# A change to a kernel

A Trainium2 kernel in raw Bass. Each change is traced through the code before it is run; then its result is given, and at the end why.

## The inputs

From the reference program:

~~~python
kernel_name = 'mk_sandwich_d1_jaxref_r4_343e3b'
_drawn_inputs = setup_inputs
def setup_inputs(seed: int=0):
    np.random.seed(seed)
    _w = jnp.asarray
    def _L0_attn_setup():
        import jax, jax.numpy as jnp
        import numpy as np
        H = 16
        G = 4
        THETA = 10000.0
        def _rope(x, cos, sin):
            x0 = x[..., ::2]
            x1 = x[..., 1::2]
            r0 = x0 * cos - x1 * sin
            r1 = x0 * sin + x1 * cos
            return jnp.stack([r0, r1], axis=-1).reshape(x.shape)
        key = jax.random.key(seed)
        ks = jax.random.split(key, 5)
        B, S, D = (2, 512, 256)
        return {'x': jax.random.normal(ks[0], (B, S, D), jnp.float32), 'Wq': jax.random.normal(ks[1], (D, D), jnp.float32) * 0.02, 'Wk': jax.random.normal(ks[2], (D, D // G), jnp.float32) * 0.02, 'Wv': jax.random.normal(ks[3], (D, D // G), jnp.float32) * 0.02, 'Wo': jax.random.normal(ks[4], (D, D), jnp.float32) * 0.02}
    _L0_attn_in = _L0_attn_setup()
    def _L0_ffn_setup():
        import jax, jax.numpy as jnp
        import numpy as np
        THRESH_FACTOR = 0.7
        def ternary_quantize(w):
            delta = THRESH_FACTOR * jnp.mean(jnp.abs(w))
            return jnp.where(w > delta, 1.0, jnp.where(w < -delta, -1.0, 0.0)).astype(w.dtype)
        key = jax.random.key(seed)
        k1, k2, k3 = jax.random.split(key, 3)
        B, S, D_IN, D_OUT = (8, 1024, 256, 256)
        inp = {'input': jax.random.normal(k1, (B, S, D_IN), dtype=jnp.float32), 'weight': jax.random.normal(k2, (D_OUT, D_IN), dtype=jnp.float32) * (1.0 / np.sqrt(D_IN)), 'alpha': jnp.ones((1,), dtype=jnp.float32), 'bias': jax.random.normal(k3, (D_OUT,), dtype=jnp.float32) * (1.0 / np.sqrt(D_IN))}
        return inp
    _L0_ffn_in = _L0_ffn_setup()
    _d = {'L0_attn_x': _L0_attn_in['x'], 'L0_attn_Wq': _L0_attn_in['Wq'], 'L0_attn_Wk': _L0_attn_in['Wk'], 'L0_attn_Wv': _L0_attn_in['Wv'], 'L0_attn_Wo': _L0_attn_in['Wo'], 'L0_ffn_weight': _L0_ffn_in['weight'], 'L0_ffn_alpha': _L0_ffn_in['alpha'], 'L0_ffn_bias': _L0_ffn_in['bias']}
    _x0 = _d['L0_attn_x']
    _d['L0_attn_x'] = jax.random.normal(jax.random.fold_in(jax.random.key(seed), 1), (8, 1024, 256), dtype=_x0.dtype)
    del _x0
    return _d
def setup_inputs(seed=0):
    import zlib
    import numpy as np
    out = dict(_drawn_inputs(seed))
    spreads = {}
    factors = {'L0_attn_Wq': 3.738, 'L0_attn_Wk': 3.697, 'L0_ffn_bias': 8.0}
    for name, (base, spread) in spreads.items():
        noise = np.random.default_rng([zlib.crc32(name.encode()), seed]).standard_normal(out[name].shape)
        drawn = base * np.exp(spread * noise) if base else spread * noise
        out[name] = jnp.asarray(drawn.astype(out[name].dtype))
    for name, factor in factors.items():
        out[name] = (out[name] * factor).astype(out[name].dtype)
    return out
~~~

## The kernel

This version passes the check below. Parts that the changes do not touch are left out, as marked.

~~~python
import concourse.bass as bass
from concourse import mybir
from contextlib import ExitStack
F32 = mybir.dt.float32
F16 = mybir.dt.float16
I32 = mybir.dt.int32
ALU = mybir.AluOpType
ACT = mybir.ActivationFunctionType
AX = mybir.AxisListType
P = 128
B, S, D = 8, 1024, 256
H, HKV = 16, 4
G = H // HKV
HD = D // H
NPAIR = HD // 2
HALF = S // 2
KT = S // P
ST = HALF // P
# ... lines 19 to 34 left out
KVP = G // 2
# ... lines 36 to 38 left out
LAG = 2
# ... lines 40 to 44 left out
FOLD = 2 * G * HALF // P
# ... lines 46 to 93 left out
class Half:
    def __init__(self, b, qc, scores=True, maxima=STEPS, turned=range(1, HKV + 1), pro=None, pro1=None,
                 epi=None, late=None, rot=None, base=0, first=0, steps=STEPS, load_x=None, mom=None, normed=None, flush=True):
# ... lines 97 to 103 left out
        self.base = base
# ... lines 105 to 123 left out
        self.last = self.alone and epi is not None
# ... lines 125 to 162 left out
    def ring_free(self, n):
        return self.base + n - RING + 1
    def done(self, *job):
        return self.base + self.place[job] + 1
def sandwich_kernel(nc, x, wq, wk, wv, wo, wf, alpha, bias, rope_q, rope_k, out):
    ctx = ExitStack()
    with ctx:
        def sb(name, shape, dt):
            return ctx.enter_context(nc.sbuf_tensor(name, shape, dt))
        def sem(name):
            return ctx.enter_context(nc.semaphore(name))
# ... lines 174 to 179 left out
        probs = sb("probs", [P, PSLOTS, G, HALF], F32)
# ... lines 181 to 183 left out
        row_max = sb("row_max", [P, 2, G * ST], F32)
        max_parts = sb("max_parts", [P, 2, 2, MROWS, KVP * ST], F16)
        max_rows = sb("max_rows", [MROWS * G * ST, 2, P], F16)
# ... lines 187 to 192 left out
        cs_q = sb("cs_q", [P, 2, S], F32)
        cs_k = sb("cs_k", [P, 2, HALF], F32)
        heads = sb("heads", [P, 2, HALF], F32)
        pairs = sb("pairs", [P, DT, HALF], F32)
        sums = sb("sums", [P, DT, FOLD], F32)
        inv_sums = sb("inv_sums", [P, DT, FOLD], F32)
        inv_rows = sb("inv_rows", [P, DT, HALF], F32)
        inv_dram = nc.dram_tensor("inv_sums_dram", (DT, 2 * G, HALF), F32, kind="Internal").ap()
        attnT = sb("attnT", [P, DT, HALF], F32)
        actT = sb("actT", [P, DT, HALF], F32)
        act_parts = sb("act_parts", [P, 2, DT, HALF], F16)
        act = sb("act", [P, ST, D], F32)
        res = sb("res", [P, ST, D], F32)
        wq_in = sb("wq_in", [P, DT, D], F32)
        wk_in = sb("wk_in", [P, DT, HKV * HD], F32)
        wv_sb = sb("wv_sb", [P, DT, HKV * HD], F32)
        wq_sb = sb("wq_sb", [P, DT, 2, NPAIR, 2, NPH], F32)
        wk_sb = sb("wk_sb", [P, DT, 2, NPAIR, HKV], F32)
        wq_parts = sb("wq_parts", [P, 2, DT, 2, P], F16)
        wk_parts = sb("wk_parts", [P, 2, DT, 2, NPAIR * HKV], F16)
        wo_sb = sb("wo_sb", [P, DT, D], F32)
        wo_parts = sb("wo_parts", [P, 2, DT, D], F16)
        attn_parts = sb("attn_parts", [P, 2, DT, HALF], F16)
        wf_in = sb("wf_in", [P, DT, D], F32)
        wf_tern = sb("wf_tern", [P, DT, D], F32)
        wf_neg = sb("wf_neg", [P, DT, D], F32)
        wfT = sb("wfT", [P, DT, D], F16)
        bias_sb = sb("bias_sb", [P, D], F32)
        alpha_sb = sb("alpha_sb", [P, 1], F32)
        alpha_unit = sb("alpha_unit", [P, 1], F32)
        abs_sum = sb("abs_sum", [P, 1], F32)
        delta = sb("delta", [P, 2], F32)
        ones = sb("ones", [P, P], F32)
        ident = sb("ident", [P, P], F32)
        ident_h = sb("ident_h", [P, P], F16)
        norms = sb("norms", [P, 2], F32)
        units = sb("scale_units", [P, 2], F32)
        scales = sb("scales", [P, 2], F32)
        exp_unit = sb("exp_unit", [P, 1], F32)
        out_norms = sb("out_norms", [P, 2], F32)
        out_units = sb("out_units", [P, 2], F32)
        out_scales = sb("out_scales", [P, 2], F32)
        out_unscale = sb("out_unscale", [P, 1], F32)
        m_half = sb("m_half", [P, KT], F32)
        def stats(name, n):
            return (sb(f"{name}_bn", [P, n, 6], F32), sb(f"{name}_mv", [P, n, 2], F32),
                    sb(f"{name}_nm", [P, n], F32), sb(f"{name}_ve", [P, n], F32),
                    sb(f"{name}_rs", [P, n], F32), sem(f"{name}_joined"))
        st_x, st_a, st_y, st_f = stats("sx", KT), stats("sa", ST), stats("sy", ST), stats("sf", ST)
        ring = ctx.enter_context(nc.psum_tensor("ring", [P, RING, 512], F32))
        smax = ctx.enter_context(nc.psum_tensor("smax", [P, 2, 2, 512], F32))
# ... lines 244 to 250 stand in the diff
        pick_k = probs[:, 2, 1, 0:HALF // 2].bitcast(F16).rearrange("p (a b m) -> p a b m", a=2, b=2)
        w_loaded = sem("w_loaded")
        proj_loaded = sem("proj_loaded")
        late_loaded = sem("late_loaded")
        consts = sem("consts")
        w_cols = sem("w_cols")
        w_high = sem("w_high")
        w_parted = sem("w_parted")
        x_high = sem("x_high")
        x_parted = sem("x_parted")
        w_prep = sem("w_prep")
        squared = sem("squared")
        summed = sem("summed")
        normed = sem("normed")
        rooted = sem("rooted")
        scaled = sem("scaled")
        abs_done = sem("abs_done")
        alpha_scaled = sem("alpha_scaled")
        x_loaded = sem("x_loaded")
        x_first = [sem(f"x_first{n}") for n in range(KT // XT_TILES)]
        res_loaded = sem("res_loaded")
        ring_full = sem("ring_full")
        ring_read = sem("ring_read")
        max_full = sem("max_full")
        max_read = sem("max_read")
        max_split = sem("max_split")
        max_loaded = sem("max_loaded")
        pv_step = sem("pv_step")
        heads_read = sem("heads_read")
        heads_moved = sem("heads_moved")
        inverted = sem("inverted")
        inv_stored = sem("inv_stored")
        inv_spread = sem("inv_spread")
        sums_folded = sem("sums_folded")
        sums_inverted = sem("sums_inverted")
        last_picked = sem("last_picked")
        last_paired = sem("last_paired")
        pick_made = sem("pick_made")
        inverses_out = sem("inverses_out")
        tile_scaled = sem("tile_scaled")
        v_ready = sem("v_ready")
        x_mom = sem("x_mom")
        a_mom = sem("a_mom")
        y_mom = sem("y_mom")
        f_mom = sem("f_mom")
        x_norm = sem("x_norm")
        a_norm = sem("a_norm")
        y_added = sem("y_added")
        y_norm = sem("y_norm")
        f_norm = sem("f_norm")
        act_part = sem("act_part")
# ... lines 302 to 328 left out
        def schedule(half, eng, prepare=None):
# ... lines 330 to 334 left out
            h = Half(0, 0, scores=False, turned=(0,), base=at, first=-LEAD, steps=0,
# ... lines 336 to 338 left out
            h = Half(0, 0, pro=1, mom=1, normed=1, load_x=2, base=at, flush=False)
            half(h)
            at += h.count
            for b in range(B - 2):
                h = Half(b, 1, pro1=b + 1, epi=(b, 0), late=(b - 1, 1) if b > 0 else None, rot=(b + 1, 0),
                         base=at, normed=b + 2)
                half(h)
                at += h.count
                h = Half(b + 1, 0, pro=b + 2, epi=(b, 1), late=(b, 0), rot=(b + 1, 1),
                         base=at, load_x=b + 3 if b + 3 < B else None,
# ... lines 349 to 351 left out
            h = Half(B - 2, 1, pro1=LAST, epi=(B - 2, 0), late=(B - 3, 1), rot=(LAST, 0), base=at)
            half(h)
            at += h.count
            h = Half(LAST, 0, epi=(B - 2, 1), late=(B - 2, 0), rot=(LAST, 1), base=at)
            half(h)
            at += h.count
            h = Half(LAST, 1, epi=(LAST, 0), late=(B - 2, 1), maxima=STEPS - LEAD, turned=range(1, HKV), base=at)
            half(h)
            at += h.count
            h = Half(B, 0, scores=False, maxima=0, turned=(), epi=(LAST, 1), late=(LAST, 0), base=at)
# ... lines 362 to 367 left out
        def join(eng, st, n, mom, nth):
# ... lines 369 to 375 left out
            eng.tensor_scalar(nm[:, :], mv[:, :, 0], -0.5, None, ALU.mult).then_inc(joined, 1)
            eng.tensor_scalar(ve[:, :], ve[:, :], 1.0 / D, EPS, ALU.mult, ALU.add).then_inc(joined, 1)
            eng.tensor_scalar(mv[:, :, 1], mv[:, :, 1], 0.5, None, ALU.mult).then_inc(joined, 1)
            eng.wait_ge(joined, at + 6)
            eng.tensor_tensor(mv[:, :, 1], mv[:, :, 1], mv[:, :, 1], ALU.mult).then_inc(joined, 1)
# ... lines 381 to 383 left out
        def normalise(eng, dst, src, st, tiles, norm, nth, per):
            _, _, nm, _, rs, _ = st
            eng.wait_ge(norm, RAISED + nth * per + 1)
            for t in tiles:
                eng.tensor_scalar(dst[:, t, :], src[:, t, :], nm[:, t:t + 1], rs[:, t:t + 1],
                                  ALU.add, ALU.mult).then_inc(norm, 1)
        def rotate_first_k(eng, mul, out):
            own, other = rot_in[:, 0, 0, :], rot_in[:, 0, 1, :]
            eng.wait_ge(k_swapped, 4 * 16)
            eng.tensor_tensor(mul[:, 0, :], own, cs_k[:, 0, :], ALU.mult).then_inc(rot_step, 1)
            eng.tensor_tensor(mul[:, 1, :], other, cs_k[:, 1, :], ALU.mult).then_inc(rot_step, 1)
            eng.wait_ge(rot_step, 2)
            eng.tensor_tensor(out, mul[:, 0, :], mul[:, 1, :], ALU.add).then_inc(rot_step, 1)
        def rotate_first_q(eng, h, r, op, done):
# ... lines 398 to 400 left out
            eng.wait_ge(ring_read, h.done("Q", 0, 1, 1))
            eng.tensor_tensor(rot_mul[:, 2 * r, :], even, cs[:, r, :], ALU.mult).then_inc(done, 1)
            eng.tensor_tensor(rot_mul[:, 2 * r + 1, :], odd, cs[:, 1 - r, :], ALU.mult).then_inc(done, 1)
            eng.wait_ge(done, 2)
            eng.tensor_tensor(rot_out[:, r, :], rot_mul[:, 2 * r, :], rot_mul[:, 2 * r + 1, :], op).then_inc(done, 1)
        def rotate_k(eng, h):
# ... lines 407 to 409 left out
            eng.tensor_tensor(rot_mul[:, 0, :], own, cs_k[:, 0, :], ALU.mult).then_inc(rot_step, 1)
            eng.tensor_tensor(rot_mul[:, 1, :], other, cs_k[:, 1, :], ALU.mult).then_inc(rot_step, 1)
# ... lines 412 to 415 left out
        def rotate_q(eng, h, row, a):
# ... lines 417 to 419 left out
            eng.wait_ge(ring_read, h.base)
            at_least(eng, rot_step, before)
            eng.tensor_tensor(rot_mul[:, 0, :], even, cs[:, 0, :], ALU.mult).then_inc(rot_step, 1)
            eng.tensor_tensor(rot_mul[:, 1, :], odd, cs[:, 1, :], ALU.mult).then_inc(rot_step, 1)
            eng.tensor_tensor(rot_mul[:, 2, :], even, cs[:, 1, :], ALU.mult).then_inc(rot_step, 1)
            eng.tensor_tensor(rot_mul[:, 3, :], odd, cs[:, 0, :], ALU.mult).then_inc(rot_step, 1)
# ... lines 426 to 447 left out
        def split_x(eng, h, n):
# ... lines 449 to 452 left out
            eng.wait_ge(ring_read, h.done("XT", dt, c))
            eng.wait_ge(ring_full, h.base)
# ... lines 455 to 473 left out
        def split_act(eng, h, nth, dt):
            eng.wait_ge(ring_read, h.done("HT", dt))
# ... lines 476 to 479 left out
        def add_bias(eng, h, tiles):
            for t in tiles:
                eng.wait_ge(ring_read, h.done("FF", t, 1) if h.alone else h.done("FF", t // 2 * 2, 2))
# ... lines 483 to 492 left out
        def scale_heads(eng, h, pair):
            eng.wait_ge(inv_spread, (h.pair0 + pair + 1) * 16)
            if pair < 0:
                eng.wait_ge(ring_full, h.base)
            elif h.epi is not None:
                eng.wait_ge(ring_full, h.done("WO", ST - 1, 1))
            eng.tensor_tensor(attnT[:, pair % DT, :], pairs[:, pair % DT, :], inv_rows[:, pair % DT, :], ALU.mult)\
# ... lines 500 to 521 left out
        def between(eng, h, s):
            if s in SCALED and (h.scores if SCALED[s] >= 0 else h.flush and not h.last):
# ... lines 524 to 555 left out
        def _(eng):
# ... lines 557 to 597 left out
            def swap_k(h):
                eng.wait_ge(ring_read, h.done("K"))
# ... lines 600 to 629 left out
            def spread_inverses(h, pair):
                at_least(eng, divided, h.pair0 + pair)
                eng.wait_ge(inv_stored, (h.pair0 + pair + 1) * 16)
                eng.dma_start(inv_rows[:, pair % DT, :],
                              inv_dram[pair % DT, :, :].unsqueeze(1).broadcast_to([2 * G, HD, HALF]))\
                   .then_inc(inv_spread, 16)
            def half(h):
                if h.load_x is not None and h.pro is None:
                    eng.wait_ge(ring_full, h.base)
                    load_x(h.load_x)
                if h.scores or h.flush:
                    eng.wait_ge(ring_full, h.base)
                if h.scores and h.qc == 0 and h.flush:
                    take_k(h.b, HKV - 1)
                for s in h.steps:
                    if s % KT == LAG and ((s > LAG and h.scores) or (s == LAG and h.flush and not h.last)):
# ... lines 646 to 656 left out
                    if s in INVERT and (h.scores if INVERT[s] >= 0 else h.flush and not h.last):
# ... lines 658 to 664 left out
                    if h.turns(s):
                        nxt = h.qc * HKV + s // KT + 1
                        qc, g = nxt // HKV % 2, nxt % HKV
                        eng.wait_ge(ring_read, h.done("MT", s // KT))
# ... lines 669 to 672 left out
                    if s in SPREAD and (h.scores if SPREAD[s] >= 0 else h.flush and not h.last):
                        spread_inverses(h, SPREAD[s])
                    if h.scores and h.qc == 1 and s % KT == 0 and s > 0 and h.b is not LAST:
                        eng.wait_ge(ring_full, h.done("ST", s - 1, G - 1))
# ... lines 677 to 693 left out
                elif h.pro1 is not None and not h.scores:
# ... lines 695 to 698 left out
        def _(eng):
# ... lines 700 to 704 left out
            for m in (ident, ident_h):
                eng.affine_select(out=m[:, :], in_=m[:, :], compare_op=ALU.not_equal, fill=1.0, base=0,
# ... lines 707 to 712 left out
            def make_picks():
# ... lines 714 to 728 left out
                eng.tensor_copy(pick_rows, ident[:, :].rearrange("p (c j r) -> p c j r", c=ST, j=G)[:, :, :, 0:1]
                                .broadcast_to([P, ST, G, HD])).then_inc(pick_made, 1)
            def square_out():
                eng.wait_ge(late_loaded, 4 * 16)
                eng.wait_ge(proj_loaded, 3 * 16)
                eng.tensor_tensor(attnT[:, :, 0:D], wo_sb[:, :, :], wo_sb[:, :, :], ALU.mult).then_inc(out_squared, 1)
                eng.tensor_tensor(actT[:, :, 0:HKV * HD], wv_sb[:, :, :], wv_sb[:, :, :], ALU.mult).then_inc(out_squared, 1)
# ... lines 736 to 744 left out
            def root_out():
# ... lines 746 to 750 left out
                eng.tensor_scalar(out_units[:, :], out_units[:, :], ENTRY_MOST, None, ALU.mult).then_inc(out_rooted, 1)
            def part_out():
                eng.tensor_scalar(wo_sb[:, :, :], wo_sb[:, :, :], out_scales[:, 0:1], None, ALU.mult).then_inc(wo_scaled, 1)
# ... lines 754 to 758 left out
            def take_v(h, b, g):
                eng.tensor_scalar(v_cols[:, g, :, :].rearrange("p k (c v) -> p k c v", v=2)[:, :, :, 0],
                                  v_next[:, :, g * HD:(g + 1) * HD], out_scales[:, 1:2], None, ALU.mult).then_inc(v_ready, 1)
            def half(h):
                for s in h.steps:
# ... lines 764 to 769 left out
                    if h.lead and s == PART_OUT:
                        eng.wait_ge(out_scaled, 1)
                        eng.wait_ge(ring_read, h.base)
# ... lines 773 to 778 left out
                    if h.scores and h.qc == 1 and s in V_TAKEN and h.b is not LAST:
                        eng.wait_ge(ring_read, h.done("VN"))
# ... lines 781 to 793 left out
        def _(eng):
# ... lines 795 to 802 left out
            def key_rows():
                eng.wait_ge(consts, CONSTS)
                for a in range(2):
                    eng.wait_ge(rows_full, a + 1)
                    for at in (0, SIDE):
                        eng.activation(k_rows[at:at + KROWS, 0, a * HALF:(a + 1) * HALF],
                                       smax[at:at + KROWS, 1, a, :], ACT.Copy).then_inc(k_loaded[0], 8)
            def query_rows():
                for slot in range(KVP):
                    eng.wait_ge(rows_full, 2 + slot + 1)
                    eng.activation(q_rows[0:SIDE + KROWS, 0, slot, :], smax[0:SIDE + KROWS, 0, slot, :], ACT.Copy)\
                       .then_inc(q_made, 1)
            def move(dst, src, unit=1.0):
                eng.activation(dst, src, ACT.Copy, scale=unit).then_inc(ring_read, 1)
            def columns(part):
                return (part[0] * HALF // 2, (part[0] + 1) * HALF // 2) if part else (0, HALF)
            def half(h):
                n = 0
                for s in h.steps:
# ... lines 822 to 827 left out
                    if h.last and s == LAG:
# ... lines 829 to 833 left out
                    for i, j in enumerate(JORDER):
                        if i == 2 and (s + LEAD) % KT == 0 and h.first < s <= h.maxima:
                            high_max(h, (s + LEAD) // KT - 1)
                        if h.scores:
                            eng.wait_ge(ring_full, h.done("ST", s, j))
                            eng.activation(probs[:, s % PSLOTS, j, :], ring[:, (h.base + n) % RING, :], ACT.Exp,
                                           scale=score_unit).then_inc(ring_read, 1)
                            n += 1
                        n = copy_jobs(h, h.jobs_behind(s, i), n)
            def high_max(h, g):
                nth, par = h.group0 + g, g % 2
                eng.wait_ge(max_read, (nth + 1) * G * ST)
                if h.scores:
                    eng.wait_ge(ring_full, h.done("MT", g - 3) if g >= 3 else h.base)
                rows = row_max[:, par, :].rearrange("p (r n) -> p r n", r=2)
                eng.activation(max_parts[:, par, :, 0, :], rows, ACT.Copy, scale=1.0 / ROW_UNIT).then_inc(max_split, 1)
            def copy_jobs(h, jobs, n):
                for job in jobs:
                    kind, a = job[0], job[1:]
                    src = ring[:, (h.base + n) % RING, :]
                    eng.wait_ge(ring_full, h.done(*job))
                    if kind == "MT":
                        par = (a[0] + 1) % 2
                        at_least(eng, max_loaded, (h.group0 + a[0]) * 32)
                        move(max_rows[:, par, :], src[0:MROWS * G * ST, 0:P // 2].bitcast(F16))
                    elif kind == "XT":
                        at_least(eng, x_parted, (h.pro - 1) * len(XT_JOBS))
                        move(xT[:, a[0], a[1] * HALF:(a[1] + 1) * HALF], src, X_UNIT)
                    elif kind == "K":
# ... lines 863 to 866 left out
                    elif kind == "Q":
# ... lines 868 to 871 left out
                    elif kind == "VT":
                        move(vT[:, :], src, 1.0 / X_UNIT)
                    elif kind == "VN":
# ... lines 875 to 877 left out
                    elif kind == "V":
# ... lines 879 to 881 left out
                    elif kind == "WT":
                        move(wfT[:, :, :].rearrange("p t n -> p (t n)"), src)
                    elif kind == "HT":
                        eng.activation(actT[:, a[0], :], src, ACT.Copy, scale=ACT_UNIT).then_inc(ring_read, 1)
                    elif kind == "WO":
# ... lines 887 to 889 left out
                    elif kind == "FF":
                        eng.activation(act[:, a[0]:a[0] + a[1], :].rearrange("p t n -> p (t n)"), src[:, 0:a[1] * D],
                                       ACT.Copy, scale=alpha_unit[:, 0:1])\
                           .then_inc(ring_read, 1)
# ... lines 894 to 896 left out
                nth = h.group0 + g
                eng.wait_ge(pv_step, (nth + 1) * KT)
                at_least(eng, heads_moved, (nth - 1) * 32)
                eng.activation(heads[:, g % 2, :], pv[:, :], ACT.Copy).then_inc(heads_read, 1)
            schedule(half, eng, prepare)
        @block.tensor
        def _(eng):
            eng.wait_ge(consts, CONSTS_FIRST)
            def warm(n):
                for _ in range(n):
                    eng.matmul(smax[:, 0, 0, 0:P], ident[:, :], ident[:, :], start=True, stop=True)
            warm(WARM)
            eng.wait_ge(squared, 2)
            for dt in range(DT):
                eng.matmul(smax[:, 1, 0, 0:D], ones[:, :], wf_tern[:, dt, :], start=(dt == 0), stop=(dt == DT - 1))
            for dt in range(DT):
                mm = eng.matmul(smax[:, 1, 1, 0:HKV * HD], ones[:, :], wf_neg[:, dt, 0:HKV * HD],
                                start=(dt == 0), stop=(dt == DT - 1))
            mm.then_inc(summed, 1)
            warm(WARM_BEHIND)
            eng.wait_ge(consts, CONSTS)
            def prepare(at):
                eng.wait_ge(ring_read, at)
            def maxima(h, g, part, side, c):
                nth = h.group0 + g
                at = h.qc * HKV + g
                qc, kv, row = at // HKV % 2, at % HKV, h.b + at // NGROUP
                if part == 0 and side == 1 and c == 0:
                    if h.scores or kv > 0:
                        eng.wait_ge(q_loaded[qc], (row + 1) * 16 * 2)
                    else:
                        eng.wait_ge(q_made, 1)
                    eng.wait_ge(k_loaded[kv], (row + 1) * 16 * 2)
                if part == 0 and side == 0 and c == 0 and not h.scores and kv == 0:
                    eng.wait_ge(q_made, 2)
                unit = 2 * part + 1 - side
                if c == 0:
                    at_least(eng, max_read, nth * G * ST + unit - 1)
                jp, qt = part // ST, part % ST
                at, to = side * SIDE, side * SIDE + KROWS
                mm = eng.matmul(smax[:, side, c, :],
                                q_rows[at:to, qc, kv * KVP + jp, qt * P:(qt + 1) * P],
                                k_rows[at:to, kv, c * 512:(c + 1) * 512], start=True, stop=True)
                if c == 1:
                    mm.then_inc(max_full, 1)
            def values(h, s, first, last):
                step = h.group0 * KT + s
                g, kt = s // KT % HKV, s % KT
                if first == 0:
                    if kt == 0:
                        at_least(eng, heads_read, h.group0 + s // KT)
                        if h.qc == 0:
# ... lines 949 to 954 stand in the diff
                for j in range(G):
                    mm = eng.matmul(pv[j * VCOLS:(j + 1) * VCOLS, cols], v_cols[:, g, kt, :],
                                    probs[:, s % PSLOTS, j, cols], start=(kt == 0 and first == 0),
                                    stop=(kt == KT - 1), skip_group_check=True)
                if last == 2:
                    mm.then_inc(pv_step, 1)
            def half(h):
                n = 0
                for s in h.steps:
                    g, kt = s // KT, s % KT
                    mg, mkt = (s + LEAD) // KT, (s + LEAD) % KT
                    parts = h.values_at(s) if (h.scores and s >= LAG) or (h.flush and s < LAG) else {}
                    if h.alone and h.pro is not None and s == KEY_ROWS:
                        key_rows()
                    if h.alone and h.pro is not None and s == QUERY_ROWS:
                        query_rows()
                    if h.last and s == 0:
# ... lines 972 to 983 stand in the diff
                        if s < h.maxima:
                            maxima(h, mg, mkt, 1 - i // 2, i % 2)
                        if h.lead and i % 2 == 1 and s < 2 - LEAD:
                            sum_out((s + LEAD) * 2 + i // 2)
                        if h.scores:
                            if i == 0 and kt == 0:
                                eng.wait_ge(max_loaded, (h.group0 + g + 1) * 32)
                            at_least(eng, ring_read, h.ring_free(n))
                            at, to = j % 2 * SIDE, j % 2 * SIDE + SROWS
                            eng.matmul(ring[:, (h.base + n) % RING, :],
                                       k_rows[at:to, g, kt * P:(kt + 1) * P],
                                       q_rows[at:to, h.qc, g * KVP + j // 2, :], start=True, stop=True)\
                               .then_inc(ring_full, 1)
                            n += 1
                        if i == 1:
                            n = projections(h, h.jobs_behind(s, i), n)
                        if i in parts:
                            values(h, s - LAG, *parts[i])
                        if i != 1:
                            n = projections(h, h.jobs_behind(s, i), n)
            def key_rows():
                eng.wait_ge(picks_made, 2 + 4 * NBLK)
                eng.wait_ge(parts_step, split_at(0, "K") + 2)
                for a in range(2):
                    for part in range(2):
                        mm = eng.matmul(smax[0:SIDE + KROWS, 1, a, :], pick_k[:, a, part, 0:SIDE + KROWS],
                                        k_parts[:, part, :], start=(part == 0), stop=(part == 1))
                    mm.then_inc(rows_full, 1)
            def query_rows():
                eng.wait_ge(parts_step, split_at(0, "Q0") + 2)
                for slot in range(KVP):
                    for part in range(2):
                        for e in range(2):
                            mm = eng.matmul(smax[0:SIDE + KROWS, 0, slot, :], pick_q[:, slot, e, part, 0:SIDE + KROWS],
                                            q_parts[:, part, e, 0, :], start=(part + e == 0), stop=(part + e == 2))
                    mm.then_inc(rows_full, 1)
            def sum_out(n):
                eng.wait_ge(out_squared, 2)
                dt = n % DT
                if n < DT:
                    mm = eng.matmul(pv[:, 0:D], ones[:, :], attnT[:, dt, 0:D], start=(dt == 0), stop=(dt == DT - 1))
                else:
                    mm = eng.matmul(pv[:, D:D + HKV * HD], ones[:, :], actT[:, dt, 0:HKV * HD],
                                    start=(dt == 0), stop=(dt == DT - 1))
                if n == 2 * DT - 1:
                    mm.then_inc(out_summed, 1)
            def fold_sums(h, which):
                eng.wait_ge(heads_read, h.group0 - 1 + which)
                for c in range(ST):
# ... lines 1033 to 1043 stand in the diff
                for job in jobs:
                    kind, a = job[0], job[1:]
                    dst = ring[:, (h.base + n) % RING, :]
                    at_least(eng, ring_read, h.ring_free(n))
                    if kind == "MT":
                        nth = h.group0 + a[0] + 1
                        par = (a[0] + 1) % 2
                        eng.wait_ge(max_split, (nth + 1) * 2)
                        mm = eng.transpose(dst[0:MROWS * G * ST, 0:P // 2].bitcast(F16),
                                           max_parts[:, par, :, :, :].rearrange("p r m n -> p (r m n)"),
                                           ident_h[:, :])
                    elif kind == "XT":
                        eng.wait_ge(x_norm, RAISED + h.pro * (KT + 1) + 1 + (a[1] + 1) * ST)
                        for t in range(ST):
                            mm = eng.transpose(dst[:, t * P:(t + 1) * P],
                                               x_in[:, a[1] * ST + t, a[0] * P:(a[0] + 1) * P],
                                               ident[:, :])
                    elif kind == "K":
                        if h.alone:
                            eng.wait_ge(w_cols, 2 * DT)
                        if h.alone and a[0] == 0:
                            eng.wait_ge(abs_done, 1)
                            eng.matmul(smax[:, 0, 1, 0:1], ones[:, :], abs_sum[:, :], start=True, stop=True).then_inc(w_prep, 1)
                        if h.alone:
                            eng.wait_ge(ring_read, h.done("XT", 1, 1))
                            products = [(wk_sb[:, dt, :, :, :].rearrange("p e i h -> p e (i h)"), xT[:, dt, :])
                                        for dt in range(DT)]
                        else:
                            eng.wait_ge(w_parted, 2)
                            eng.wait_ge(x_parted, h.pro * len(XT_JOBS))
                            products = [(wk_parts[:, wm, dt, :, :], x_parts[:, xm, dt, :])
                                        for xm, wm in PRODUCTS for dt in range(DT)]
                        first, last = (a[0] * HALF // 2, (a[0] + 1) * HALF // 2) if a else (0, HALF)
                        for k, (w, xs) in enumerate(products):
                            for half_of, eo in ((0, 0), (0, 1), (1, 0), (1, 1)):
                                tile = (half_of * 2 + eo) * NPAIR * HKV
                                mm = eng.matmul(dst[tile:tile + NPAIR * HKV, 0:last - first], w[:, eo, :],
                                                xs[:, half_of * HALF + first:half_of * HALF + last],
                                                start=(k == 0), stop=(k == len(products) - 1),
                                                skip_group_check=True)
                    elif kind == "Q" and h.alone:
                        eng.wait_ge(w_cols, 6 * DT)
                        first, last = (a[2] * HALF // 2, (a[2] + 1) * HALF // 2) if a[2:] else (0, HALF)
                        at = a[0] * HALF
                        for dt in range(DT):
                            mm = eng.matmul(dst[:, 0:last - first],
                                            wq_sb[:, dt, a[1], :, :, :].rearrange("p i r h -> p (i r h)"),
                                            xT[:, dt, at + first:at + last], start=(dt == 0), stop=(dt == DT - 1))
                    elif kind == "Q":
                        eng.wait_ge(w_parted, 2)
                        eng.wait_ge(x_parted, (h.pro1 if a[0] else h.pro) * len(XT_JOBS))
                        at = a[0] * HALF
# ... lines 1096 to 1099 left out
                    elif kind == "WT":
# ... lines 1101 to 1105 left out
                    elif kind == "VT":
# ... lines 1107 to 1111 left out
                    elif kind == "VN":
                        eng.wait_ge(ring_read, h.done("VT"))
                        for t in range(ST):
                            mm = eng.transpose(dst[:, t * P:(t + 1) * P], vT[:, t * P:(t + 1) * P], ident[:, :])
                    elif kind == "V":
# ... lines 1117 to 1124 left out
                    elif kind == "HT":
# ... lines 1126 to 1129 left out
                    elif kind == "WO":
                        if h.alone:
                            eng.wait_ge(divided, (h.epi[0] * 2 + h.epi[1] + 1) * 2 - 1)
                            eng.wait_ge(tile_scaled, a[0] + 1)
# ... lines 1134 to 1142 left out
                    elif kind == "FF":
# ... lines 1144 to 1155 left out
        def _(eng):
            def part_columns():
                for dt in range(DT):
                    for eo in range(2):
                        eng.tensor_scalar(wk_sb[:, dt, eo, :, :],
                                          wk_in[:, dt, :].rearrange("p (h i e) -> p e i h", h=HKV, e=2)[:, eo],
                                          scales[:, 1:2], W_UNIT, ALU.mult, ALU.mult).then_inc(w_cols, 1)
                for dt in range(DT):
                    for eo in range(2):
                        for side in range(2):
                            eng.tensor_scalar(wq_sb[:, dt, eo, :, side, :],
                                              wq_in[:, dt, :].rearrange("p (h r i e) -> p r e i h", h=NPH, r=2, e=2)[:, side, eo],
                                              scales[:, 0:1], W_UNIT, ALU.mult, ALU.mult).then_inc(w_cols, 1)
            def square_weights():
                eng.wait_ge(w_loaded, 2 * 16)
                eng.tensor_tensor(wf_tern[:, :, :], wq_in[:, :, :], wq_in[:, :, :], ALU.mult).then_inc(squared, 1)
                eng.tensor_tensor(wf_neg[:, :, 0:HKV * HD], wk_in[:, :, :], wk_in[:, :, :], ALU.mult)\
                   .then_inc(squared, 1)
            def measure_weights():
                eng.wait_ge(summed, 1)
                eng.tensor_reduce(norms[:, 0:1], smax[:, 1, 0, 0:D], AX.X, ALU.max).then_inc(normed, 1)
                eng.tensor_reduce(norms[:, 1:2], smax[:, 1, 1, 0:HKV * HD], AX.X, ALU.max).then_inc(normed, 1)
                eng.wait_ge(normed, 2)
                eng.tensor_scalar(norms[:, :], norms[:, :], NORM_LEAST, None, ALU.max).then_inc(normed, 2)
            def scale_weights():
                eng.wait_ge(rooted, 1)
                eng.tensor_scalar(units[:, :], units[:, :], ENTRY_MOST, None, ALU.mult).then_inc(scaled, 1)
# ... lines 1183 to 1187 left out
            def scale_scores():
                eng.tensor_tensor(exp_unit[:, :], scales[:, 0:1], scales[:, 1:2], ALU.mult).then_inc(scaled, 1)
# ... lines 1190 to 1192 left out
                eng.tensor_scalar(exp_unit[:, :], exp_unit[:, :], 1.25, None, ALU.mult).then_inc(scaled, 1)
# ... lines 1194 to 1197 left out
                eng.tensor_scalar(exp_unit[:, :], exp_unit[:, :], SCALE, None, ALU.mult).then_inc(scaled, 1)
            def swap_first_k(h):
                eng.wait_ge(ring_read, h.done("K", 1))
# ... lines 1201 to 1208 left out
            def scale_out():
# ... lines 1210 to 1213 left out
                eng.tensor_tensor(out_unscale[:, :], out_scales[:, 0:1], out_scales[:, 1:2], ALU.mult).then_inc(out_scaled, 1)
                eng.wait_ge(out_scaled, 2)
                eng.reciprocal(out_unscale[:, :], out_unscale[:, :]).then_inc(out_scaled, 1)
            def prepare_forward():
                eng.wait_ge(late_loaded, 4 * 16)
                eng.tensor_scalar(alpha_unit[:, :], alpha_sb[:, :], 1.0 / ACT_UNIT, None, ALU.mult)\
                   .then_inc(alpha_scaled, 1)
                eng.wait_ge(w_prep, 1)
                eng.tensor_scalar(delta[:, 0:1], smax[:, 0, 1, 0:1], 1.0 / (D * D), THRESH, ALU.mult, ALU.mult)\
                   .then_inc(w_prep, 1)
                eng.wait_ge(w_prep, 2)
                eng.tensor_scalar(delta[:, 1:2], delta[:, 0:1], -1.0, None, ALU.mult).then_inc(w_prep, 1)
            def join_here(st, n, mom, nth):
# ... lines 1227 to 1232 left out
                eng.tensor_scalar(nm[:, :], mv[:, :, 0], -1.0, None, ALU.mult).then_inc(mom, 1)
                eng.tensor_scalar(ve[:, :], mv[:, :, 1], EPS, None, ALU.add).then_inc(mom, 1)
            def due(s, when, first, last):
                at = when.index(s) if s in when else 0
                return range(at + min(first, when.count(s)), at + min(last, when.count(s)))
            def statistics(h, s, first, last):
                for mom, when in h.moments:
                    for t in due(s, when, first, last):
                        if mom == 0:
                            eng.wait_ge(x_first[t // XT_TILES], 16)
                        elif t == 0:
# ... lines 1244 to 1249 left out
                for t in due(s - h.behind, A_MOM, first, last):
                    if t == 0:
                        eng.wait_ge(a_norm, RAISED + nth * (ST + 1))
                    eng.wait_ge(ring_read, h.done("WO", t, 1))
# ... lines 1254 to 1256 left out
                for t in due(s - h.behind, Y_MOM, first, last):
                    if t == 0:
                        eng.wait_ge(y_norm, RAISED + nth * (ST + 1))
                    eng.wait_ge(y_added, nth * ST + t + 1)
                    eng.bn_stats(st_y[0][:, t, :], res[:, t, :]).then_inc(y_mom, 1)
                    if h.alone and t == ST - 1:
                        join_here(st_y, ST, y_mom, nth)
                for t in due(s - h.behind, F_MOM, first, last):
                    if t == 0:
                        eng.wait_ge(f_norm, RAISED + nth * (ST + 2))
                    eng.wait_ge(biased, nth * ST + t + 1)
                    eng.bn_stats(st_f[0][:, t, :], act[:, t, :]).then_inc(f_mom, 1)
                    if h.alone and t == ST - 1:
                        join_here(st_f, ST, f_mom, nth)
            def reduce_max(h, g, unit):
                eng.wait_ge(max_full, (h.group0 + g) * G * ST + unit + 1)
                side, at = 1 - unit % 2, (1 - unit % 2) * KVP * ST + unit // 2
                eng.tensor_reduce(row_max[:, g % 2, at:at + 1],
                                  smax[:, side, :, :].rearrange("p c n -> p (c n)"),
                                  AX.X, ALU.max).then_inc(max_read, 1)
            def invert(h, pair):
                eng.wait_ge(heads_moved, (h.pair0 + pair + 1) * 2 * 32)
                eng.reciprocal(inv_sums[:, pair % DT, :], sums[:, pair % DT, :]).then_inc(inverted, 1)
            def split_max(h, g):
                nth, par = h.group0 + g, g % 2
                eng.wait_ge(max_split, nth * 2 + 1)
                rows = row_max[:, par, :].rearrange("p (r n) -> p r n", r=2)
                eng.scalar_tensor_tensor(max_parts[:, par, :, 1, :], rows, 1.0 / ROW_UNIT, max_parts[:, par, :, 0, :],
                                         ALU.mult, ALU.subtract).then_inc(max_split, 1)
            def half(h):
                for s in h.steps:
                    g, part = (s + LEAD) // KT, (s + LEAD) % KT
                    room = h.between_units(s)
                    if s < h.maxima:
                        if part == 0:
                            at_least(eng, max_split, (h.group0 + g - 1) * 2)
                        reduce_max(h, g, 2 * part)
                        statistics(h, s, 0, room)
                        reduce_max(h, g, 2 * part + 1)
                        if part == 0 and s > h.first:
                            split_max(h, g - 1)
                        if h.lead and s == NORM_OUT:
                            norm_out()
                        if h.lead and s == SCALE_OUT:
                            scale_out()
                    else:
                        statistics(h, s, 0, room)
                        if s == h.maxima and s > h.first:
                            split_max(h, g - 1)
                    if h.last and s in (0, LAG):
                        which = s // LAG
                        eng.wait_ge(sums_folded, 1 + which)
                        eng.reciprocal(inv_fold[:, which * P:(which + 1) * P], fold_out[:, which * P:(which + 1) * P])\
                           .then_inc(sums_inverted, 1)
                    if h.last and s == LAG:
# ... lines 1312 to 1321 stand in the diff
                        between(eng, h, s)
                    statistics(h, s, room, KT)
                    if h.alone and h.pro is not None:
                        if s == h.x_norm - 1:
                            square_weights()
                        if s == h.x_norm:
                            measure_weights()
                            between(eng, h, s)
                            scale_weights()
                            prepare_forward()
                        if s == Q_ROT_FIRST:
                            swap_first_k(h)
                            rotate_first_k(eng, probs[:, 0, :, :], probs[:, 0, 2, :])
                            split_k(eng, 0, probs[:, 0, 2, :])
                            rotate_first_q(eng, h, 0, ALU.subtract, rot_first)
                            rotate_first_q(eng, h, 1, ALU.add, rot_other)
                            eng.wait_ge(rot_first, 3)
                            eng.wait_ge(rot_other, 3)
                            eng.sem_inc(rot_step, ROT_OPS[1])
                            split_q(eng, 0, 0)
                            scale_scores()
# ... lines 1343 to 1349 stand in the diff
RAISED = 1
CONSTS = 8
CONSTS_FIRST = 6
WP_TURNED = 7
def rope_tables():
    import numpy as np
    inv = 1.0 / THETA ** (np.arange(0, D, 2, dtype=np.float32) / np.float32(D))
    ang = np.arange(S, dtype=np.float32)[None, :] * inv.astype(np.float32)[:, None]
    cs = np.stack([np.cos(ang), np.sin(ang)]).astype(np.float32)
    q = cs.reshape(2, NPH, 2, NPAIR, S).transpose(0, 3, 2, 1, 4).reshape(2, P, S)
    c, sn = (cs[i, :NPAIR].reshape(NPAIR, 2, HALF).transpose(1, 0, 2) for i in range(2))
    k = np.zeros((2, 2, NPAIR, HKV, 2, HALF), np.float32)
    k[:, :, :, :, 0] = c[:, None, :, None]
    k[:, 0, :, :, 1] = -sn[:, :, None]
    k[:, 1, :, :, 1] = sn[:, :, None]
    return np.ascontiguousarray(q), k.reshape(P, 2, HALF)
_INS = ["L0_attn_x", "L0_attn_Wq", "L0_attn_Wk", "L0_attn_Wv", "L0_attn_Wo", "L0_ffn_weight",
        "L0_ffn_alpha", "L0_ffn_bias"]
def kernel(**inputs):
    import numpy as np
    import concourse.bacc as bacc
    from concourse.bass_utils import run_bass_kernel_spmd as run
    nc = bacc.Bacc("TRN2", target_bir_lowering=False, num_devices=1)
    arrays = {f"in_{n}": np.ascontiguousarray(inputs[n]) for n in _INS}
    arrays["rope_q"], arrays["rope_k"] = rope_tables()
    args = [nc.dram_tensor(n, a.shape, F32, kind="ExternalInput").ap() for n, a in arrays.items()]
    out = nc.dram_tensor("out_0", (B, S, D), F32, kind="ExternalOutput").ap()
    sandwich_kernel(nc, *args, out)
    r = run(nc, [arrays], core_ids=[0])
    return r.results[0]["out_0"]
~~~

## The check

Each version is built for the chip and then run in the instruction-level simulator with its race detector on. The run must end, and the outputs must be finite and agree with the reference within bounds. A version can fail by a data race, a semaphore race, a deadlock, NaN or inf, wrong values, a read of memory that it has not written, or a refusal by the build. The simulator fills memory that was never written with NaN and refuses most reads of bytes that still belong to an earlier tile.

## Change 1, to the kernel above

~~~diff
--- before.py
+++ after.py
@@ -244,7 +244,7 @@
         pv = ctx.enter_context(nc.psum_tensor("pv", [P, 512], F32))
         fold_out = smax[:, 0, 1, 0:2 * P]
         picked = smax[P // 2:P, 1, 0, :]
-        inv_out = smax[:, 1, 1, :]
+        inv_out = (smax[:, 1, 1, 0:HALF // 2], smax[:, 0, 0, 0:HALF // 2])
         pick_rows = wq_in[:, 0, :].rearrange("p (c j d) -> p c j d", c=ST, j=G)
         inv_fold = wq_in[:, 1, :]
         pick_q = probs[:, 2, 0, :].bitcast(F16).rearrange("p (s e b m) -> p s e b m", s=KVP, e=2, b=2)
@@ -949,6 +949,8 @@
                             eng.wait_ge(v_ready, h.b * HKV + g + 1)
                     if s >= 0:
                         eng.wait_ge(ring_read, h.done("ST", s, G - 1))
+                    elif h.last:
+                        eng.wait_ge(ring_read, h.base + (s + 1) * G)
                     else:
                         eng.wait_ge(ring_read, h.base)
                 cols = slice(first * HALF // 2, last * HALF // 2)
@@ -972,12 +974,14 @@
                         eng.wait_ge(max_read, h.group0 * G * ST)
                         fold_sums(h, 0)
                         eng.wait_ge(pick_made, 1)
-                        put_inverses(0)
                     if h.last and s == LAG:
+                        eng.wait_ge(sums_inverted, 1)
+                        put_inverses(0, (0, 1))
                         fold_sums(h, 1)
                         eng.matmul(picked, ident[:, 0:P:2], heads[:, 1, :], start=True, stop=True).then_inc(last_picked, 1)
-                        warm(WARM_FOLD)
-                        put_inverses(1)
+                        put_inverses(0, (2, 3))
+                        eng.wait_ge(sums_inverted, 2)
+                        put_inverses(1, range(ST))
                     if h.last and s in WARM_AT:
                         warm(WARM_AT[s])
                     for i, j in enumerate(JORDER):
@@ -1033,11 +1037,10 @@
                     mm = eng.matmul(fold_out[c * VCOLS:(c + 1) * VCOLS, which * P:(which + 1) * P], ident[:, 1:P:G],
                                     heads[:, which, c * P:(c + 1) * P], start=True, stop=True, skip_group_check=True)
                 mm.then_inc(sums_folded, 1)
-            def put_inverses(which):
-                eng.wait_ge(sums_inverted, 1 + which)
+            def put_inverses(which, tiles):
                 at = which * P // 2
-                for t in range(ST):
-                    eng.matmul(inv_out[at:at + P // 2, t * P:(t + 1) * P], pick_rows[:, t, :, :].rearrange("p j d -> p (j d)"),
+                for t in tiles:
+                    eng.matmul(inv_out[t // 2][at:at + P // 2, t % 2 * P:(t % 2 + 1) * P], pick_rows[:, t, :, :].rearrange("p j d -> p (j d)"),
                                inv_fold[:, which * P:(which + 1) * P], start=True, stop=True, skip_group_check=True)\
                        .then_inc(inverses_out, 1)
             def projections(h, jobs, n):
@@ -1312,10 +1315,10 @@
                         eng.wait_ge(heads_moved, (h.group0 - 1) * 32)
                         eng.wait_ge(last_paired, 1)
                         eng.wait_ge(ring_full, h.base)
-                        eng.wait_ge(inverses_out, 2 * ST)
                         for t in range(ST):
+                            eng.wait_ge(inverses_out, ST + t // 2 * 2 + 2)
                             eng.tensor_tensor(attnT[:, 1, t * P:(t + 1) * P], pairs[:, 1, t * P:(t + 1) * P],
-                                              inv_out[:, t * P:(t + 1) * P], ALU.mult).then_inc(tile_scaled, 1)
+                                              inv_out[t // 2][:, t % 2 * P:(t % 2 + 1) * P], ALU.mult).then_inc(tile_scaled, 1)
                     if s in INVERT and (h.scores if INVERT[s] >= 0 else h.flush and not h.last):
                         invert(h, INVERT[s])
                     if h.alone and h.epi is not None:
@@ -1343,7 +1346,6 @@
             schedule(half, eng)
 WARM = 14
 WARM_BEHIND = 10
-WARM_FOLD = 8
 WARM_AT = {12: 38, 22: 16}
 NORM_LEAST = 1e-30
 ENTRY_MOST = 724.0
~~~

### Trace

1. The diff, hunk by hunk.
- `inv_out` goes from one view of bank `smax[:, 1, 1]` to a pair: `smax[:, 1, 1, 0:256]` and `smax[:, 0, 0, 0:256]`.
- `values` gains an `elif h.last` wait on `ring_read`, `h.base + (s + 1) * G`.
- In the tensor stream, `put_inverses(0)` leaves step 0. At `s == LAG` it is split round `fold_sums(h, 1)` and the `picked` matmul, `warm(WARM_FOLD)` goes, and the `sums_inverted` waits move to the callers.
- `put_inverses(which, tiles)` loops over the named tiles and indexes the pair.
- On vector, the single wait `inverses_out >= 2 * ST` becomes one wait per tile.
- `WARM_FOLD` is deleted.

2. Shapes. HALF = 512, P = 128, ST = 4, G = 4. Each view is 256 fp32 columns, so two tiles of 128. For t = 0..3, `t // 2` gives 0, 0, 1, 1 and `t % 2 * P` gives 0, 128, 0, 128. All stay inside the views. Each output is 64 partitions starting at 0 or 64, by 128 fp32 columns, in one 2 KiB bank. The stationary and moving operands keep their slices. The vector read takes one PSUM input (`inv_out`) and one SBUF input (`pairs`), which the Trainium skill's PSUM page permits. No new memory is allocated.

3. Does bank `smax[:, 0, 0]` still have readers when the inverses arrive? Earlier `reduce_max` reads side 0, both banks, by vector. At step 0 of the last half the tensor stream keeps `eng.wait_ge(max_read, h.group0 * G * ST)`, counting every unit of every earlier group, and `put_inverses` comes later on the same queue. The last half has `maxima=0`, so no maxima matmul writes there again. Earlier warm-up and `query_rows` uses of the bank belong to the start of the kernel. That suspicion closes on the `max_read` line.

4. Count of `inverses_out`. Tensor order at LAG = 2: `put_inverses(0, (0, 1))` brings it to 1, 2; `put_inverses(0, (2, 3))` to 3, 4; `put_inverses(1, range(4))` to 5, 6, 7, 8. Vector waits `ST + t // 2 * 2 + 2`: 6, 6, 8, 8. At 6, partitions 0-63 and 64-127 of tiles 0 and 1 are written. At 8, tiles 2 and 3 are. Every increment sits on a matmul, and the skill's TensorE page has matmuls complete in program order, so 6 cannot be met by another set.

5. Does vector read a bank that the tensor engine is still writing? From count 6, vector reads tiles 0 and 1 in bank `[1, 1]`, while the remaining matmuls (7 and 8) write tiles 2 and 3 in bank `[0, 0]`. These are different banks. Tiles 2 and 3 are read only after 8. The split into two banks is exactly what makes the early wait safe.

6. Fold bank `[0, 1]`. Vector's first reciprocal reads `fold_out[:, 0:128]` after `sums_folded >= 1`; `fold_sums(h, 1)` then writes columns 128:256 of the same bank. Formerly the wait inside `put_inverses(0)` at step 0 separated them. Now `eng.wait_ge(sums_inverted, 1)` stands at LAG ahead of `fold_sums(h, 1)`, so the read is over. The second reciprocal waits `sums_folded >= 2`. While it runs, the tensor engine writes `picked` in bank `[1, 0]` and inverses in `[0, 0]`; no collision. It writes `inv_fold` columns 128:256, while the matmuls of `which = 0` read 0:128. `put_inverses(1, ...)` follows `sums_inverted >= 2`.

7. `pick_rows`: `eng.wait_ge(pick_made, 1)` remains at step 0, ahead of all inverse matmuls. `start=True` on each tile clears bits of the whole bank's written quadrants but not data, and no group here accumulates over several matmuls, so tile 0's data survives tile 1.

8. The `values` wait. In the last half, at step 0 the argument is s = -2: wait is `h.base - 4`. At step 1, s = -1: wait is `h.base`. For s = -2 the data are the probabilities of the preceding half's step 30 of 32. Does `h.base - 4` cover them? Scalar consumes ring entries in order, and `h.base` is the count of all earlier halves' entries. The preceding half's step 31 contributes four "ST" entries after all four of step 30, and any copy jobs there only add more. So step 30's last exponential has count at most `h.base - 4`. The wait covers it; `ring_read` increments printed all come from scalar's queue, strict FIFO.

9. Did the former `ring_read >= h.base` at step 0 protect something else? Ring slots have their own `at_least(eng, ring_read, h.ring_free(n))`. `pv` is not restarted at kt = 6, since `start` needs kt = 0, and the tensor engine only accumulates there. `fold_sums` waits on `heads_read`. Step 31's probabilities still wait on `h.base`. Nothing printed leans on the stronger wait.

10. Does a warm matmul damage the inverses? `warm` writes `smax[:, 0, 0, 0:P]`, now tile 2's columns. The `WARM_FOLD` call, which would have fallen between the pieces, is removed. `WARM_AT` runs 38 at step 12 and 16 at step 22, after the inverses on the queue. Could they run before vector reads tile 2, or collide with it? The "WO" job in this half waits `eng.wait_ge(tile_scaled, a[0] + 1)`; once the tile for a[0] = 3 is issued, `tile_scaled >= 4` and all reads are over. The steps of the WO jobs are in left-out lines, so their position before step 12 is not printed. WO is the first stage of the tail, ahead of statistics, HT and FF, and its tiles become ready directly after LAG; the printed lines show no warm call ahead of it.

11. Deadlock at LAG. Tensor waits `sums_inverted >= 1`, given by vector's step 0 after `sums_folded >= 1`, which the tensor engine issued at its own step 0. Then `fold_sums(h, 1)` waits `heads_read`, fed by `pv_step` from step 1's values. `sums_inverted >= 2` follows `sums_folded >= 2`, already issued. Vector's waits of 6 and 8 follow its second reciprocal, so no cycle forms. Moving the step 0 wait later only loosens it.

12. Vector's write of `attnT[:, 1]` now starts sooner, but the waits `heads_moved`, `last_paired` and `ring_full >= h.base` all stay in front of it, so old readers and the source `pairs` remain ordered.

13. Weighing: no fault found in the printed lines. The riskiest new access is tile 2 sharing bank `[0, 0]` with `warm`; the line expected to close it is `eng.wait_ge(tile_scaled, a[0] + 1)`, with the WO schedule unseen. The next riskiest, the reads after count 6, is closed by the bank split. The forecast is a pass.

Verdict before the run: it passes the check (chance of passing: 84 in 100).

### Result

The version passed the check.

## Why change 1 passed

A near version failed with a data race:

~~~text
PsumBankConflict: PSUM bank conflict (core 0): DVE READ(smax) and the earlier PE WRITE(smax) both use PSUM bank 6, partitions 64-95, and nothing orders them: the earlier instruction is PE instruction #9074 and engine DVE is only synchronized with PE instructions through #9071.
Prior Instruction I-22900 :  PE Matmult out=[dt.float32@smax_set+132992:[[2048, 64], [1, 128]]] in=[dt.float32@wq_in_set+384:[[512, 128], [1, 128]], dt.float32@wq_in_set+192:[[512, 128], [1, 64]]] start_tensor_calc=True stop_tensor_calc=True tile_size=(128, 64) tile_position=(0, 64)  update:S[inverses_out]++1
[cut]
~~~

From that version to this one:

~~~diff
--- before.py
+++ after.py
@@ -245,5 +245,5 @@
         fold_out = smax[:, 0, 1, 0:2 * P]
         picked = smax[P // 2:P, 1, 0, :]
-        inv_out = smax[:, 1, 1, :]
+        inv_out = (smax[:, 1, 1, 0:HALF // 2], smax[:, 0, 0, 0:HALF // 2])
         pick_rows = wq_in[:, 0, :].rearrange("p (c j d) -> p c j d", c=ST, j=G)
         inv_fold = wq_in[:, 1, :]
@@ -1041,5 +1041,5 @@
                 at = which * P // 2
                 for t in tiles:
-                    eng.matmul(inv_out[at:at + P // 2, t * P:(t + 1) * P], pick_rows[:, t, :, :].rearrange("p j d -> p (j d)"),
+                    eng.matmul(inv_out[t // 2][at:at + P // 2, t % 2 * P:(t % 2 + 1) * P], pick_rows[:, t, :, :].rearrange("p j d -> p (j d)"),
                                inv_fold[:, which * P:(which + 1) * P], start=True, stop=True, skip_group_check=True)\
                        .then_inc(inverses_out, 1)
@@ -1317,7 +1317,7 @@
                         eng.wait_ge(ring_full, h.base)
                         for t in range(ST):
-                            eng.wait_ge(inverses_out, ST + t + 1)
+                            eng.wait_ge(inverses_out, ST + t // 2 * 2 + 2)
                             eng.tensor_tensor(attnT[:, 1, t * P:(t + 1) * P], pairs[:, 1, t * P:(t + 1) * P],
-                                              inv_out[:, t * P:(t + 1) * P], ALU.mult).then_inc(tile_scaled, 1)
+                                              inv_out[t // 2][:, t % 2 * P:(t % 2 + 1) * P], ALU.mult).then_inc(tile_scaled, 1)
                     if s in INVERT and (h.scores if INVERT[s] >= 0 else h.flush and not h.last):
                         invert(h, INVERT[s])
~~~

The place most easily broken is vector's early read of the inverses while the tensor engine still writes others. The near version kept one bank, `inv_out = smax[:, 1, 1, :]`, and waited `ST + t + 1`, so tile 0 was read at count 5.

Its message names the matmul with output offset 132992: 64 rows of 2048, plus 1920, which is bank `[1, 1]`, column 384, hence tile 3. The operands `wq_in_set+384` and `wq_in_set+192` agree: `which` = 1, t = 3. That is the eighth inverse matmul, #9074. DVE is ordered only through #9071, the fifth if the four are consecutive, so the cut DVE reader is likely tile 0's `tensor_tensor`. Columns differ; bank and partitions 64-95 do not.

In this version tiles 0 and 1 lie in `smax[:, 1, 1, 0:HALF // 2]` and tiles 2 and 3 in `smax[:, 0, 0, 0:HALF // 2]`. `ST + t // 2 * 2 + 2` gives 6, 6, 8, 8: each read starts after the last write to its bank among these matmuls, and matmuls 7 and 8 go to the other bank.

The deciding rule, that accesses of two engines to one bank and quadrant must be ordered even at disjoint columns, comes from the message and from the Trainium skill's PSUM page, which adds that the chip raises an error. Chip: not run.

The trace in hindsight. The forecast was right. Step 5 decided it, on step 4's counts: reads at 6, 6, 8, 8, with matmuls 7 and 8 in bank `[0, 0]`. The near run shows that reads from count 5 in a single bank race. It differs in both the bank and the waits, and both are needed: with the split alone, tile 0's read at count 5 could meet matmul 6 in bank `[1, 1]`; with the new waits alone, the read at 6 could meet matmuls 7 and 8. 

Recounted: step 8's `h.base - 4` at s = -2 and `h.base` at s = -1 follow from `(s + 1) * G`; step 9's kt = 6 is -2 modulo 8.

Step 10 rested on left-out lines: where the WO jobs stand relative to `WARM_AT` step 12 is not printed, and "ahead of statistics, HT and FF" does not fix that position. The simulator pass settles for the checker that these warm matmuls neither race with nor spoil tile 2. It also settles, there, the shorter `ring_read` wait of steps 8 and 9 and the deadlock doubt of step 11.

To carry over. When a PSUM read is released before all writes of a tile set are finished, list which bank and quadrants each remaining matmul writes: disjoint columns do not separate two engines, a separate bank does.
